# A change to a kernel

A Trainium2 kernel in raw Bass. Each change is traced through the code before it is run; then its result is given, and at the end why.

## The inputs

From the reference program:

~~~python
kernel_name = 'mk_gnn_ffn_d2_gnn_r16_70a71f'
~~~

The reference program's inputs, by name, type and shape:

~~~text
x: float32 [6250, 256]
src: int32 [100000]
dst: int32 [100000]
edge_attr_64: float32 [100000, 64]
L0_gnn_u: float32 [64, 128]
L0_gnn_W1: float32 [448, 512]
L0_gnn_b1: float32 [512]
L0_gnn_W2: float32 [512, 256]
L0_gnn_b2: float32 [256]
L0_ffn_Wr: float32 [256, 8]
L0_ffn_br: float32 [8]
L0_ffn_W1: float32 [8, 256, 512]
L0_ffn_b1: float32 [8, 512]
L0_ffn_W2: float32 [8, 512, 256]
L0_ffn_b2: float32 [8, 256]
L0_ffn_gamma: float32 [256]
L0_ffn_beta: float32 [256]
L1_gnn_W: float32 [256, 256]
L1_ffn_gate_w: float32 [256, 8]
L1_ffn_gate_b: float32 [8]
L1_ffn_w1: float32 [8, 256, 1024]
L1_ffn_b1: float32 [8, 1024]
L1_ffn_w2: float32 [8, 1024, 256]
L1_ffn_b2: float32 [8, 256]
~~~

## The kernel

This version passes the check below. Parts that the changes do not touch are left out, as marked.

~~~python
import concourse.bass as bass
from concourse import mybir
from contextlib import ExitStack
NODES, EDGES, D, DE, DG = 6250, 100000, 256, 64, 128
P = 125
T, ET = NODES // P, EDGES // P
GT = 2
G, N = T // GT, GT * P
EB = 10
B = ET // EB
K = 5
HID0, HID1, HID2 = 512, 512, 1024
E, CAP = 8, 977
# ... lines 14 to 42 left out
assert GA * NK >= KD
FARM = 131072.0
WN = 96
# ... lines 46 to 51 stand in the diff
NV = 4
NS = 4
FAR = 65536.0
# ... lines 55 to 68 left out
class Steps:
    def __init__(self, sem=None):
        self.sem, self.base, self.k = sem, 0, 0
    def up(self):
        self.k += 1
        return 1
    def value(self):
        return self.base + self.k
def in_turns(eng, steps, body, total, head, tail, unit, first=0):
    per = 0
    for g in range(first, first + head):
        had = steps.value()
        body(g)
        per = steps.value() - had
    start = steps.value()
    with eng.Fori((first + head) // unit, (total - tail) // unit) as i:
        for s in range(unit):
            g = i * unit + s
            steps.base, steps.k = start + (g - first - head) * per, 0
            body(g, s)
            assert steps.k == per
    steps.base, steps.k = start + (total - tail - first - head) * per, 0
    for g in range(total - tail, total):
        body(g)
# ... lines 93 to 99 left out
def build(nc, a, out):
# ... lines 101 to 103 left out
    with ctx:
        def sb(name, shape, dt=f32):
            return ctx.enter_context(nc.sbuf_tensor(name, shape, dt))
        def sem(name):
            return ctx.enter_context(nc.semaphore(name))
# ... lines 109 to 131 left out
        xh = sb("xh", [P, 2, GT, D])
        xTg = area("xTg", [128, 2, 2, N])
        yb = sb("yb", [P, 2, GT, D])
        wk_area = sb("wk", [P, 2 * GT * D])
        wk = wk_area[:, :].rearrange("p (s t d) -> p s t d", s=2, t=GT)
        ends = area("ends", [128, 2 * 8 * N])
        KEPT = 3 * ET
# ... lines 139 to 143 left out
        ident = sb("ident", [128, 128])
        before = sb("before", [P, P])
        ones_all = sb("ones", [128, P])
# ... lines 147 to 161 left out
        stat = sb("stat", [P, 2, GT, 6])
# ... lines 163 to 169 left out
        stat5 = sb("stat5", [P, 5, 6])
        mv5 = sb("mv5", [P, 5, 2])
        mv1 = sb("mv1", [P, T, 2])
# ... lines 173 to 176 left out
        dis = sb("dis", [P, T])
# ... lines 178 to 193 left out
        gw = sb("gw", [128, 2, E])
# ... lines 195 to 197 left out
        ps = ctx.enter_context(nc.psum_tensor("ps", [128, 8, 512], f32))
# ... lines 199 to 202 left out
        S, o = cut(big, P, o, 2 * EB * P)
# ... lines 204 to 206 left out
        S = S.rearrange("p (s t q) -> p s t q", s=2, t=EB)
# ... lines 208 to 271 left out
        h0_whole = ends[:, 0:2 * 8 * N].rearrange("p (s m n) -> p s m n", s=2, m=8)
        h0_lo = over("h0_lo", "ends", 0, [128, 2, 8, N])
# ... lines 274 to 276 left out
        h_row = wk_area[:, GT * D:2 * GT * D].rearrange("p (t d) -> p t d", t=GT)
# ... lines 278 to 281 left out
        accT = big[:, 0:2 * NB].rearrange("p (c n) -> p c n", c=2)
# ... lines 283 to 294 left out
        hT_flat = hT[:, :, :, :].rearrange("p s m n -> p (s m n)")
        h_in_r = over("h_in_r", "hT", 0, [128, 3, 2, D])
        dst_sel, o = cut(hT_flat, BR, 3 * 2 * D, 2 * 720)
        dst_sel = dst_sel.bitcast(bf16).rearrange("p (s q) -> p s q", s=2)
        kept_dst, o = cut(hT_flat, BR, o, KS)
        at_words, o = cut(hT_flat, 1, o, NHB)
        at_words = at_words.bitcast(i32)
        range_words, o = cut(hT_flat, 1, o, len(RANGES) + 1)
        range_words = range_words.bitcast(i32)
        assert o <= 4000
        kept_lo = xTg[:, :, :, :].rearrange("p a c n -> p (a c n)")[:, 0:KS]
        idx4 = idx_a[:, :, :].rearrange("p s (j k) -> p (s j) k", j=2)
        tab_in = ends[:, 2800:2800 + 2 * ND * TB + ND]
# ... lines 308 to 314 left out
        slot_token, slot_none, slot_from, slot_to = (wk_area[0:P, k * E * ST:(k + 1) * E * ST] for k in range(4))
        slot_from, slot_to = slot_from.bitcast(u32), slot_to.bitcast(u32)
        gate = big[0:P, 8240:8240 + 10 * T * E].rearrange("p (k q) -> p k q", k=10)
# ... lines 318 to 323 stand in the diff
        XE = -(-2 * ST * XW // 8) * 8
        assert XE + 2 * HID2 + 8 * D <= 8240
# ... lines 326 to 335 left out
        xT_hi = over("xT_hi", "xTg", 0, [128, 2, 2, N])
# ... lines 337 to 348 left out
        s_dve, s_pool = sem("dve_steps"), sem("pool_steps")
# ... lines 350 to 378 left out
        s_onto, s_offs, s_gk, s_pair, s_acc = sem("window_select_set"), sem("window_offsets_set"), [sem(f"half_block_gathered{i}") for i in range(4)], sem("window_sums_in_psum"), sem("window_sums_added")
        s_idx = sem("step_indices_set")
# ... lines 381 to 387 stand in the diff
        s_xe, s_wE = [sem(f"slot_rows_in{i}") for i in range(2)], [sem(f"wE_in{i}") for i in range(2)]
        s_t5, s_t5hi, s_t5lo = sem("slots_T_in_psum"), sem("slots_T_hi"), sem("slots_T_lo")
# ... lines 390 to 398 left out
        s_accT, ACCT = s_cmm, G
        s_upd, UPD = s_h0, 4 * G
        s_hplo, HPLO = s_h1, 2 * G
        s_endk, ENDK = s_raw, 32
        s_tabs, TABS = s_t1, G
# ... lines 404 to 418 left out
        def _(sp):
            steps = Steps()
# ... lines 421 to 432 left out
            def load_hidden(g, s=None):
                s = g % 2 if s is None else s
# ... lines 435 to 466 left out
            sp.dma_start(ends_kept, ends[0:P, 0:KEPT]).then_inc(s_kept, 16)
# ... lines 468 to 484 left out
            def store_h(g, s=None):
                if isinstance(g, int) and g == G - 2:
                    sp.wait_ge(s_oB, G)
                    sp.dma_start(ends[0:P, 0:KEPT], ends_kept).then_inc(s_back, 16)
# ... lines 489 to 532 left out
            def store_x3(g, s=None):
                s = g % 2 if s is None else s
                n = bass.ds(g * GT, GT)
                sp.wait_ge(s_upd, UPD + g + 1)
# ... lines 537 to 546 left out
            sp.wait_ge(s_upd, UPD + 1)
# ... lines 548 to 566 left out
        def _(act):
# ... lines 568 to 572 left out
            def low_column(b):
# ... lines 574 to 581 left out
                act.activation(to_row[k], pos[:, n], ACT.Copy).then_inc(s_col, 1)
# ... lines 583 to 597 left out
            act.dma_start(gw[:, :, :], a["L1_ffn_gate_w"].rearrange("(c p) e -> p c e", p=128)).then_inc(s_cst, 16)
# ... lines 599 to 611 left out
            def T0_copy(g, s):
                act.wait_ge(s_t0, g + 1)
                act.activation(xTg[:, s], ps[:, s, 0:2 * N].rearrange("p (c n) -> p c n", c=2), ACT.Copy).then_inc(s_t0e, 1)
# ... lines 615 to 640 left out
            def place_kept(c, part):
# ... lines 642 to 645 left out
                with act.Fori(*KEEP_PARTS[part]) as h:
                    first = act.value_load(first_words[0:1, bass.ds(c * TB + h, 1)], min_val=0, max_val=KD - CAPS[c])
                    first = nc.s_assert_within(first, 0, KD - CAPS[c], skip_runtime_bounds_check_because="a bucket starts at a tile of its chunk")
                    act.activation(to[:, :, bass.ds(h, 1), o_:o_ + CAPS[c]].rearrange("p c a k -> p c (a k)"), keep[:, :, bass.ds(first, CAPS[c])], ACT.Copy).then_inc(s_kset, 1)
# ... lines 650 to 661 left out
            def aT_copy(g, s):
                act.wait_ge(s_aT, g + 1)
                act.activation(aT[:, s], ps[0:DE, 6, s * N:(s + 1) * N], ACT.Copy).then_inc(s_aTe, 1)
# ... lines 665 to 697 left out
            def x_hi(g, s):
                if not (isinstance(g, int) and g < 2):
                    act.wait_ge(s_hB, g * 4 - 4)
                act.activation(xB_hi[:, s], xnT[:, :, bass.ds(g * N, N)], ACT.Copy).then_inc(s_xhi, 1)
            def T2_copy(g, s):
                act.wait_ge(s_t2, g + 1)
                act.activation(xTg[:, s], ps[:, 0, 0:2 * N].rearrange("p (c n) -> p c n", c=2), ACT.Copy).then_inc(s_t2e, 1)
# ... lines 705 to 713 left out
            def hidden0(g, s):
                def hi(i):
                    act.wait_ge(s_hBe, g * 4 + (i + 1))
                    act.activation(h_hi[:, s, 2 * i:2 * i + 2, :], h0_whole[:, s, 2 * i:2 * i + 2, :], ACT.Copy).then_inc(s_hBhi, 1)
# ... lines 718 to 727 left out
            def ln1_again(g, s):
                if not (isinstance(g, int) and g < 2):
                    act.wait_ge(s_yr, YR + g - 1)
                for t in range(GT):
                    n = bass.ds(g * GT + t, 1)
                    i_ = act.activation(yb[:, s, t, :], x[:, n, :].rearrange("p a d -> p (a d)"), ACT.Identity, bias=ln1_bias[:, n], scale=rstd1[:, n])
                i_.then_inc(s_z, 1)
            def ffn0(g, s=None):
                fixed = isinstance(g, int)
                s = g % 2 if s is None else s
# ... lines 738 to 751 left out
            for k in range(2):
                h = slice(k * HID1, (k + 1) * HID1)
                act.activation(wB1_hi[:, :, h], wB1[:, :, h], ACT.Copy).then_inc(s_wBhi, 1)
            x_hi(0, 0)
            for k in range(2):
                h = slice(4 * k, 4 * k + 4)
                act.activation(wB2_hi[:, h, :], wB2[:, h, :], ACT.Copy, scale=wcol[:, k:k + 1]).then_inc(s_wBhi, 1)
# ... lines 759 to 761 left out
            in_turns(act, steps, ffn0, G, 4, 3, 2)
# ... lines 763 to 765 left out
            def sources(hb, slot, gathers):
                if not (isinstance(hb, int) and hb < 4):
                    act.wait_ge(s_gk[slot], gathers * (16 * HW))
                act.activation(idx4[:, slot, :], src_f[:, bass.ds((HB0 + hb) * HW, HW)], ACT.Copy).then_inc(s_idx, 1)
# ... lines 770 to 777 left out
            def adjacency_copy(r, q, i):
                w, s = RANGES[r][0], q % 2
                act.wait_ge(s_adj, ADJ + q + 12 * i + 1)
# ... lines 781 to 790 stand in the diff
                    if not (isinstance(hb, int) and hb >= NHB):
                        select_nodes(hb, (m + 2) % 4)
# ... lines 793 to 800 left out
            def msg_copy(b, s=None):
                s = b % 2 if s is None else s
                act.wait_ge(s_mmm, b + 1)
                if not (isinstance(b, int) and b < 2):
# ... lines 805 to 814 stand in the diff
                for k in range(K):
                    for c in range(8):
# ... lines 817 to 827 stand in the diff
                act.activation(weight_piece(k, w1_hi[es], w2_hi[es]), weight_piece(k, w1E[:, es], w2E[:, es]), ACT.Copy).then_inc(s_whi, 1)
            def T5_hi(q, s):
                act.wait_ge(s_t5, q + 1)
                act.activation(xT_hi[:, s], ps[:, s, 0:2 * N].rearrange("p (c n) -> p c n", c=2), ACT.Copy).then_inc(s_t5hi, 1)
            def hidden5(q, s, es):
                fixed = isinstance(q, int)
                def hi(i):
                    act.wait_ge(s_h5e, q * 4 + (i + 1))
                    act.activation(h_hi[:, s, 2 * i:2 * i + 2, :], h_whole[:, 2 * i:2 * i + 2, :], ACT.Copy).then_inc(s_hhi, 1)
# ... lines 837 to 848 left out
            def expert(e, es=None):
                last = isinstance(e, int) and e == E - 1
                es = e % 2 if es is None else es
# ... lines 852 to 870 left out
            in_turns(act, steps, expert, E, 2, 2, 2)
        @block.gpsimd
        def _(pool):
            steps = Steps()
            nc.gpsimd.memset(ident[:, :], 0.0).then_inc(s_pool, steps.up())
            nc.gpsimd.memset(not_first[:, :], 0.0).then_inc(s_pool, steps.up())
            nc.gpsimd.memset(before[:, :], 0.0).then_inc(s_pool, steps.up())
            nc.gpsimd.memset(ones_all[:, :], 1.0).then_inc(s_pool, steps.up())
# ... lines 879 to 922 left out
            nc.gpsimd.tensor_tensor(dis[:, :], deg[:, :], neg_half[:, :], ALU.pow).then_inc(s_pool, steps.up())
            pool.wait_ge(s_pool, steps.value())
            nc.gpsimd.tensor_tensor(dis[:, :], dis[:, :], has[:, :], ALU.mult).then_inc(s_dis, 1)
# ... lines 926 to 929 left out
            def hidden0_lo(g, s, quarters):
                for i in quarters:
                    m = slice(2 * i, 2 * i + 2)
                    pool.wait_ge(s_hBhi, g * 4 + (i + 1))
                    nc.gpsimd.tensor_tensor(h0_lo[:, s, m, :], h0_whole[:, s, m, :], h_hi[:, s, m, :].bitcast(f32), ALU.subtract).then_inc(s_hBlo, 1)
            def h_lo_part(g):
                pool.wait_ge(s_hrow, g + 1)
                nc.gpsimd.tensor_tensor(h_part_r[:, :, 1], h_row, h_part_r[:, :, 0].bitcast(f32), ALU.subtract).then_inc(s_hplo, 1)
# ... lines 938 to 991 left out
            def hidden_lo(q, s):
                if not (isinstance(q, int) and q < 2):
                    pool.wait_ge(s_o5, q - 1)
                for i in range(4):
                    m = slice(2 * i, 2 * i + 2)
                    pool.wait_ge(s_hhi, q * 4 + (i + 1))
                    nc.gpsimd.tensor_tensor(h_lo[:, s, m, :], h_whole[:, m, :], h_hi[:, s, m, :].bitcast(f32), ALU.subtract).then_inc(s_hlo, 1)
# ... lines 999 to 1037 left out
        def _(dve):
            v = nc.vector
            st = Steps(s_dve)
            unsorted = Steps(s_dvf)
            def settle(c=st):
                dve.wait_ge(c.sem, c.value())
            def settle_fixed():
                settle()
                dve.nop(nofuse=True)
# ... lines 1047 to 1062 left out
            def positions(c):
# ... lines 1064 to 1067 left out
                total, full, rest, tiles, rows, starts = (bk_one[:, i:i + 1] for i in range(6))
# ... lines 1069 to 1091 left out
                v.tensor_tensor(bk_cnt, bk_ends[:, 1:TB + 1], bk_ends[:, 0:TB], ALU.subtract).then_inc(s_hist, 1)
# ... lines 1093 to 1101 left out
                v.scalar_tensor_tensor(tiles, rest, 0.0, full, ALU.is_gt, ALU.add).then_inc(s_dve, st.up())
                settle()
                v.tensor_scalar(rows, tiles, float(BR), None, ALU.mult).then_inc(s_hist, 1)
                dve.wait_ge(s_histp, 3 * c + 2)
                base = ps[0:P, 5, 64:64 + TB]
                v.scalar_tensor_tensor(base, ps[0:P, 5, 0:TB], -1.0 - FAR, bk_ends[:, 0:TB], ALU.add, ALU.subtract).then_inc(s_dve, st.up())
# ... lines 1108 to 1110 left out
                v.tensor_tensor(count, count, base.unsqueeze(2).to_broadcast([P, TB, n]), ALU.add).then_inc(s_dve, st.up())
# ... lines 1112 to 1143 left out
            v.tensor_scalar(step_off[:, 0:1], step_off[:, 0:1], 512.0 - PB * CW, float(CW), ALU.mult, ALU.add).then_inc(s_dve, st.up())
            settle()
            v.tensor_scalar(step_off[0:1, 0:1], step_off[0:1, 0:1], 0.0, None, ALU.mult).then_inc(s_dve, st.up())
# ... lines 1147 to 1163 stand in the diff
            for c in range(4, len(CB)):
                positions(c)
            dve.wait_ge(s_raw, 32)
# ... lines 1167 to 1172 left out
            for c in range(ND):
                b_ = EB * CFIRST[FIRST_OF[c]]
                v.tensor_scalar(windows[:, 2 * CFIRST[c]:2 * (CLAST[c] + 1)], dst_f[0:1, b_:b_ + 1].to_broadcast([1, 2 * CB[c]]),
# ... lines 1176 to 1185 left out
            v.tensor_tensor(not_dst.rearrange("p (b k) -> p b k", k=HW), ps[0:P, 3, 0:2 * B].unsqueeze(2).to_broadcast([P, 2 * B, HW]),
                            dst_f.rearrange("p (b k) -> p b k", k=HW), ALU.subtract).then_inc(s_dve, st.up())
# ... lines 1188 to 1195 left out
            def count_hot(q, s):
# ... lines 1197 to 1199 left out
                v.tensor_tensor(ohh[:, s], hi_near.unsqueeze(1).to_broadcast([P, CT, T]),
                                hi[:, n].unsqueeze(2).to_broadcast([P, CT, T]), ALU.is_equal).then_inc(s_dve, st.up())
                v.tensor_tensor(ohl[:, s], lo_near[0:P, 0:P].unsqueeze(1).to_broadcast([P, CT, P]),
                                lo[:, n].unsqueeze(2).to_broadcast([P, CT, P]), ALU.is_equal).then_inc(s_csel, 1)
            def ln0_rows(g, s=None):
                s = g % 2 if s is None else s
# ... lines 1206 to 1216 left out
            v.tensor_scalar(in_order[:, :], ps[0:1, 4, 16:17], bk_ge[0:1, 250:251], float(EDGES), ALU.subtract, ALU.is_equal).then_inc(s_sched, 1)
# ... lines 1218 to 1222 left out
            def sorted_hot(g, s=None, kept=True):
# ... lines 1224 to 1229 left out
                v.tensor_tensor(node_hot[:, s % 2], lo_near.unsqueeze(1).to_broadcast([BR, GA, BR]),
                                rows2[:, s, :, CW:CW + 1].to_broadcast([BR, GA, BR]), ALU.is_equal).then_inc(s_hot2, 1)
# ... lines 1232 to 1245 left out
            def rows_to_add(s, col, rows, done, c=st):
                v.tensor_tensor(SL, S[:, s], not_first[:, :].unsqueeze(1).to_broadcast([P, EB, P]), ALU.mult).then_inc(c.sem, c.up())
# ... lines 1248 to 1265 left out
            def ln_stats(rows, s, stat_, mv_, var_, ready, meanwhile=None):
                dve.nop(nofuse=True)
                for t in range(GT):
                    v.bn_stats(stat_[:, s, t, :], rows(t)).then_inc(s_dve, st.up())
# ... lines 1270 to 1272 left out
                for t in range(GT):
                    v.bn_aggr(mv_[:, s, t, :], stat_[:, s, t, :]).then_inc(s_dve, st.up())
# ... lines 1275 to 1291 left out
            def mlp(g, s=None):
# ... lines 1293 to 1298 left out
                xs = x[:, bass.ds(g * GT, GT), :]
                dve.wait_ge(s_o0, g + 1)
                v.tensor_tensor(yb[:, s], ps[0:P, 4 + s, :].rearrange("p (t d) -> p t d", t=GT),
                                b2A[:, :].unsqueeze(1).to_broadcast([P, GT, D]), ALU.add).then_inc(s_o0e, 1)
                dve.wait_ge(s_o0e, g + 1)
                v.tensor_tensor(xs, xs, yb[:, s], ALU.add).then_inc(s_dve, st.up())
# ... lines 1305 to 1307 left out
                v.tensor_copy(mv1[:, bass.ds(g * GT, GT), :], mv2[:, s]).then_inc(s_dve, st.up())
# ... lines 1309 to 1313 left out
            v.scalar_tensor_tensor(ln1_bias[:, :], mv1[:, :, 0:1].rearrange("p t a -> p (t a)"), -1.0, rstd1[:, :], ALU.mult, ALU.mult).then_inc(s_lnb, 1)
# ... lines 1315 to 1321 left out
            def less_max(dst, src_, n):
                v.tensor_reduce(rt[:, 9, 6:7], src_, AX, ALU.max).then_inc(s_dve, st.up())
                settle()
                v.tensor_scalar(dst, src_, rt[:, 9, 6:7], None, ALU.subtract).then_inc(s_e1, 1)
# ... lines 1326 to 1346 left out
            v.tensor_scalar(rt[:, 10, 0:2], rt[:, 13, 0:2], rt[:, 13, 0:1], None, ALU.subtract).then_inc(s_e1, 1)
# ... lines 1348 to 1356 left out
            def x_lo(g, s):
                dve.wait_ge(s_xhi, g + 1)
                v.tensor_tensor(xB_lo[:, s], xnT[:, :, bass.ds(g * N, N)], xB_hi[:, s].bitcast(f32), ALU.subtract).then_inc(s_xlo, 1)
            for k in range(2):
                h = slice(k * HID1, (k + 1) * HID1)
                dve.wait_ge(s_wBhi, k + 1)
                v.tensor_tensor(wB1_lo[:, :, h], wB1[:, :, h], wB1_hi[:, :, h].bitcast(f32), ALU.subtract).then_inc(s_wBlo, 1)
            x_lo(0, 0)
            for k in range(2):
                h = slice(4 * k, 4 * k + 4)
                dve.wait_ge(s_wBhi, k + 3)
                v.scalar_tensor_tensor(wB2_lo[:, h, :], wB2[:, h, :], wcol[:, k:k + 1], wB2_hi[:, h, :].bitcast(f32), ALU.mult, ALU.subtract).then_inc(s_wBlo, 1)
            x_lo(1, 1)
            x_lo(2, 0)
            def ffn0(g, s=None):
                fixed = isinstance(g, int)
                s = g % 2 if s is None else s
                xs = x[:, bass.ds(g * GT, GT), :]
# ... lines 1375 to 1386 left out
                v.tensor_tensor(xs, xs, wide(beta), ALU.add).then_inc(s_dve, st.up())
# ... lines 1388 to 1402 left out
                for t in range(GT):
                    i_ = v.tensor_scalar(xh[:, s, t, :], x[:, bass.ds(g * GT + t, 1), :].rearrange("p a d -> p (a d)"),
                                         mv2[:, s, t, 0:1], rstd2[:, s, t:t + 1], ALU.subtract, ALU.mult)
                i_.then_inc(s_x2, 1)
            in_turns(dve, st, ffn0, G, 2, 3, 2)
            def add_window(hb, s):
                word = dve.value_load(at_words[0:1, bass.ds(hb, 1)], min_val=0, max_val=NODES)
                word = nc.s_assert_within(word, 0, NODES, skip_runtime_bounds_check_because="a window starts at a node")
                rows = accT[:, :, bass.ds(word, WN)]
# ... lines 1412 to 1415 left out
            def add_range(r):
                w = RANGES[r][0]
                word = dve.value_load(range_words[0:1, r:r + 1], min_val=0, max_val=NB - w)
                word = nc.s_assert_within(word, 0, NB - w, skip_runtime_bounds_check_because="a range is set to end at NB at most")
                dve.wait_ge(s_prod, PROD + (r + 1) * TB)
                dve.wait_ge(s_acc, 16 * (r + 1) - (r < len(RANGES) - 1))
                for c in range(2):
                    rows = accT[:, c, bass.ds(word, w)]
# ... lines 1424 to 1426 left out
            def select_edges(r, h, q, i):
# ... lines 1428 to 1431 left out
                v.tensor_tensor(node_sel[:, s, 0:n, :], near[:, 0:BR].unsqueeze(1).to_broadcast([BR, n, BR]),
                                kept_lo[:, bass.ds(h * n + KEPT_AT[r], n)].unsqueeze(2).to_broadcast([BR, n, BR]), ALU.is_equal)
                v.tensor_tensor(dst_sel[:, s, 0:n * w].rearrange("p (k w) -> p k w", w=w), near[:, 0:w].unsqueeze(1).to_broadcast([BR, n, w]),
                                dst_rel[:, bass.ds(h * n + REL_AT[r], n)].unsqueeze(2).to_broadcast([BR, n, w]), ALU.is_equal).then_inc(s_dsel2, 1)
# ... lines 1436 to 1442 left out
            sorted_ = Steps(s_tabs)
            sorted_.base = TABS
# ... lines 1445 to 1450 stand in the diff
                    v.tensor_scalar(range_words[0:1, r:r + 1], base[0:1, :], float(off), None, ALU.add).then_inc(s_tabs, sorted_.up())
                    v.tensor_scalar(less_base[:, r:r + 1], base, -1.0, -(FARM + off + 1.0), ALU.mult, ALU.add).then_inc(s_tabs, sorted_.up())
                for k, (r, c) in enumerate(MADD):
                    v.tensor_tensor(to_rel[k], tab_in[:, c * TB:(c + 1) * TB].unsqueeze(2).to_broadcast([BR, TB, CAPS[c]]),
                                    iota_f[:, 0:CAPS[c]].unsqueeze(1).to_broadcast([BR, TB, CAPS[c]]), ALU.is_gt).then_inc(s_tabs, sorted_.up())
                settle(sorted_)
                for k, (r, c) in enumerate(MADD):
                    v.tensor_scalar(to_rel[k], to_rel[k], FARM, less_base[:, r:r + 1], ALU.mult, ALU.add).then_inc(s_tabs, sorted_.up())
                settle(sorted_)
                for k, (r, c) in enumerate(MADD):
                    o_ = sum(CAPS[j] for j in RANGES[r][1] if j < c)
                    n = STEP_TILES[r]
                    v.tensor_tensor(dst_rel[:, REL_AT[r]:REL_AT[r] + TB * n].rearrange("p (h k) -> p h k", h=TB)[:, :, o_:o_ + CAPS[c]],
                                    kept_dst[:, KEPT_AT[r]:KEPT_AT[r] + TB * n].rearrange("p (h k) -> p h k", h=TB)[:, :, o_:o_ + CAPS[c]],
                                    to_rel[k], ALU.add).then_inc(s_tabs, sorted_.up())
                settle(sorted_)
                for r in range(len(RANGES)):
                    select_edges(r, 0, r * TB, 0)
                    if r:
                        add_range(r - 1)
# ... lines 1471 to 1484 stand in the diff
                    xs = x[:, n, :].rearrange("p a d -> p (a d)")
                    i_ = v.scalar_tensor_tensor(xs, acc[:, n, :].rearrange("p a d -> p (a d)"), dis[:, n], xs, ALU.mult, ALU.add)
                i_.then_inc(s_upd, 1)
            def msg_select(b, s, turn):
                c = unsorted
# ... lines 1490 to 1496 left out
                v.tensor_tensor(S[:, s], rowb[:, s], col.unsqueeze(2).to_broadcast([P, EB, P]), ALU.is_equal).then_inc(c.sem, c.up())
                settle(c)
                rows_to_add(s, col, idx_b[:, s, :], s_dsel, c)
            def sum_tables(g, s, turn):
                c = unsorted
                dve.wait_ge(s_drow[s], turn * (16 * K) + 16 * (B // 2))
                for k in range(1, K):
                    o_ = acc[:, bass.ds(g * GT, GT), :] if k == K - 1 else yb[:, s]
                    v.tensor_tensor(o_, tab[:, s, 0] if k == 1 else yb[:, s], tab[:, s, k], ALU.add).then_inc(
# ... lines 1506 to 1510 left out
            v.memset(big[:, 0:2 * NB], 0.0).then_inc(s_dve, st.up())
            settle()
# ... lines 1513 to 1519 stand in the diff
                by_turns(msg_select, (0, B), unsorted)
                by_turns(sum_tables, (0, G - 1), unsorted)
# ... lines 1522 to 1529 stand in the diff
                v.tensor_tensor(o_, i0, i1, op).then_inc(s_dve, st.up())
                settle()
# ... lines 1532 to 1536 left out
                settle()
            def per_token(k):
                return g50[:, k, :].unsqueeze(2).to_broadcast([P, T, E])
# ... lines 1540 to 1549 stand in the diff
            red(g50[:, 0, :], gate3[:, 0], ALU.max)
            v.tensor_tensor(gate3[:, 1], gate3[:, 0], per_token(0), ALU.subtract).then_inc(s_gate, 1)
            dve.wait_ge(s_e1x, 4)
            red(g50[:, 1, :], gate3[:, 1], ALU.add)
            red(g50[:, 2, :], gate3[:, 1], ALU.max)
# ... lines 1555 to 1557 left out
            tt(gate3[:, 2], gate3[:, 1], per_token(2), ALU.is_ge)
            ts(gate3[:, 3], gate3[:, 2], -float(E), float(E), ALU.mult, ALU.add)
            tt(gate3[:, 4], gate3[:, 3], per_expert(e_iota[:, :]), ALU.add)
            red(g50[:, 4, :], gate3[:, 4], ALU.min)
            v.tensor_tensor(gate3[:, 5], per_expert(e_iota[:, :]), per_token(4), ALU.is_equal).then_inc(s_gate, 1)
# ... lines 1563 to 1567 left out
            for e in range(E):
                v.tensor_tensor_scan(gate3[:, 9, :, e], gate3[:, 8, :, e], gate3[:, 7, :, e], 0.0, ALU.mult, ALU.add).then_inc(s_dve, st.up())
            settle()
            tt(gate3[:, 9], gate3[:, 9], gate3[:, 7], ALU.subtract)
            tt(gate3[:, 9], gate3[:, 9], gate3[:, 6], ALU.add)
            tt(gate3[:, 9], gate3[:, 9], gate3[:, 5], ALU.mult)
            red(g50[:, 5, :], gate3[:, 9], ALU.add)
            ts(g50[:, 6, :], g50[:, 5, :], float(CAP), None, ALU.is_lt)
            ts(tile_end, e_iota[:, :], float(P), None, ALU.mult)
            tt(gate3[:, 9], g50[:, 5, :].unsqueeze(2).to_broadcast([P, T, ST]), tile_end.unsqueeze(1).to_broadcast([P, T, ST]), ALU.is_ge)
            red(g50[:, 7, :], gate3[:, 9], ALU.add)
# ... lines 1579 to 1582 left out
            tt(g50[:, 11, :], g50[:, 9, :], g50[:, 6, :], ALU.mult)
            v.tensor_scalar(g50[:, 12, :], n_iota[:, :], 1.0, None, ALU.add).then_inc(s_gate, 1)
            dve.wait_ge(s_gate, 4)
            for c in range(T // EB):
# ... lines 1587 to 1590 left out
                v.tensor_tensor(hi_, lo_iota[:, 1:1 + E * ST].unsqueeze(1).to_broadcast([P, EB, E * ST]),
                                g50[:, 11, n].unsqueeze(2).to_broadcast([P, EB, E * ST]), ALU.is_equal).then_inc(s_dve, st.up())
                v.tensor_tensor(lo_, lo_iota[:, 0:P].unsqueeze(1).to_broadcast([P, EB, P]),
                                g50[:, 10, n].unsqueeze(2).to_broadcast([P, EB, P]), ALU.is_equal).then_inc(s_dve, st.up())
                settle()
                v.tensor_tensor(hi_, hi_, g50[:, 12, n].unsqueeze(2).to_broadcast([P, EB, E * ST]), ALU.mult).then_inc(s_hot, 1)
# ... lines 1597 to 1603 left out
            def split_weights(e, es, k):
                piece = weight_piece(k, w1E[:, es], w2E[:, es])
                dve.wait_ge(s_whi, e * 4 + (k + 1))
                v.tensor_tensor(weight_piece(k, w1_lo[:, es], w2_lo[:, es]), piece, weight_piece(k, w1_hi[es], w2_hi[es]).bitcast(f32),
                                ALU.subtract).then_inc(s_wlo, 1)
            def T5_lo(q, s):
                dve.wait_ge(s_t5hi, q + 1)
                v.tensor_tensor(xT_lo[:, s], ps[:, s, 0:2 * N].rearrange("p (c n) -> p c n", c=2), xT_hi[:, s].bitcast(f32), ALU.subtract).then_inc(s_t5lo, 1)
# ... lines 1612 to 1618 left out
            def expert_out(e, es=None):
                fixed = isinstance(e, int)
                es = e % 2 if es is None else es
                for j in range(QE):
# ... lines 1623 to 1641 left out
                    v.tensor_tensor(r[:, 0], ps[0:P, 4 + s, :].rearrange("p (t d) -> p t d", t=GT),
                                    b2E[:, es, :].unsqueeze(1).to_broadcast([P, GT, D]), ALU.add).then_inc(s_dve, st.up())
# ... lines 1644 to 1673 left out
        def _(pe):
            steps = Steps()
            mm, tr = nc.tensor.matmul, nc.tensor.transpose
# ... lines 1677 to 1697 left out
            mm(ps[:, 3, 0:2 * B], ones[0:1, 0:1].to_broadcast([1, 128]), windows[:, :], start=True, stop=True).then_inc(s_schp, 1)
# ... lines 1699 to 1873 left out
            in_turns(pe, steps, ffn0, G, 4, 3, 2)
# ... lines 1875 to 1896 left out
            def products(r, q, i, first=False, last=False):
                w, s, slot = RANGES[r][0], q % 2, q % 3
                pe.wait_ge(s_adje, ADJE + q + 12 * i + 1)
                pe.wait_ge(s_hin[slot], HIN[slot] + 16 * (q // 3 + 1) + 64 * i)
                for c in range(2):
# ... lines 1902 to 1907 stand in the diff
                        q = r * TB + k + 1
# ... lines 1909 to 1914 stand in the diff
                    if r:
                        pe.wait_ge(s_radd, RADD + r)
                    turns(pe, r, sum_turn)
                    products(r, r * TB + TB - 1, 0, last=True)
            def sums_T(g, s):
                if g >= 2:
# ... lines 1921 to 1927 stand in the diff
                for j in range(2):
                    pe.wait_ge(s_gk[2 * s + j], turns * (16 * HW))
                if not first:
                    pe.wait_ge(s_mcp, b)
# ... lines 1932 to 1942 stand in the diff
                msg_sums(0, 0, 1, first=True)
                msg_sums(1, 1, 1)
                with pe.Fori(1, B // 2) as i:
# ... lines 1946 to 1973 stand in the diff
            for c in range(T // EB):
                pe.wait_ge(s_hot, c + 1)
# ... lines 1976 to 1979 left out
            def T5(q, s):
# ... lines 1981 to 1983 left out
                for t in range(GT):
                    for c in range(2):
                        i_ = tr(ps[:, s, c * N + t * P:c * N + (t + 1) * P], xh[:, s, t, c * 128:(c + 1) * 128], ident[0:P, 0:P])
# ... lines 1987 to 2012 left out
            def expert(e, es=None):
                last = isinstance(e, int) and e == E - 1
                es = e % 2 if es is None else es
# ... lines 2016 to 2048 left out
~~~

## The check

Each version is built for the chip and then run in the instruction-level simulator with its race detector on. The run must end, and the outputs must be finite and agree with the reference within bounds. A version can fail by a data race, a semaphore race, a deadlock, NaN or inf, wrong values, a read of memory that it has not written, or a refusal by the build. The simulator fills memory that was never written with NaN and refuses most reads of bytes that still belong to an earlier tile. The race detector takes semaphore waits and drains, with what follows from them, as order. Queue order serves between TensorE's matmuls and transposes, except in the row-tile case below; on another engine it does not order a compute instruction's write after an earlier compute instruction's read, whatever the distance. It also counts as data races, when nothing orders them, two engines on one PSUM bank and 32-partition quadrant, reads included; two matmuls from different row tiles of one tiling mode into one bank and quadrant; and two Pool instructions in which different Q7 cores both read or both write the same 16 partitions, the cores being counted from each operand's start partition. A wait on an engine's compute instruction covers its earlier compute instructions. Most reads of SBUF or PSUM bytes last written under another tensor's name are refused, padding included.

## Change 1, to the kernel above

~~~diff
--- before.py
+++ after.py
@@ -46,6 +46,7 @@
 HB0 = 2 * DB
 NHB = 2 * B - HB0
 NB = NODES + 128
+IW = 128 + E
 FIRST_OF_RANGE = tuple(min(r for r in range(len(RANGES)) if c in RANGES[r][1]) for c in range(ND))
 MADD = tuple((r, c) for r in range(len(RANGES)) for c in RANGES[r][1])
 WP = GA // 2
@@ -318,6 +319,11 @@
         gate3 = gate.rearrange("p k (t e) -> p k t e", t=T)
         g50 = xg[:, :, :, :].rearrange("p s t d -> p (s t d)")[:, 0:16 * T].rearrange("p (k t) -> p k t", k=16)
         prob = row3[:, :, PROB - D]
+        acc_gate = wk_area[0:P, 0:2 * T * E].rearrange("p (t c e) -> p t c e", t=T, c=2)
+        x_gate = yb[:, :, :, :].rearrange("p s t d -> p (s t d)")[:, 0:T * E]
+        x_now = xh[:, 0, 0, :]
+        xT1 = ends[:, KEPT:KEPT + 2 * P].rearrange("p (c n) -> p c n", c=2)
+        id_gw = hT_flat[:, 3608:3608 + 2 * IW].rearrange("p (c n) -> p c n", c=2)
         tile_end, gate_sum = g50[:, 14, 0:E], g50[:, 15, 0:E]
         from_idx = idx_a[:, :, 0:ST]
         out_idx = idx_b[:, :, 0:ST]
@@ -381,7 +387,7 @@
         s_dvf, s_branch, s_fzd, s_fs = sem("dve_steps_unsorted"), sem("branch_zeros_set"), sem("node_tables_zeroed"), sem("node_tables_summed")
         s_drow = [sem(f"dst_rows_then_tables_in{i}") for i in range(2)]
         s_mt = [sem(f"msg_scattered{k}") for k in range(K)]
-        s_v3, s_r3, s_t3, s_t3e, s_l3 = sem("ln3_var"), sem("ln3_rstd"), sem("x3_T_in_psum"), sem("x3_T_in_sbuf"), sem("gate_in_psum")
+        s_v3, s_r3, s_t3, s_t3e, s_l3 = sem("ln3_var"), sem("ln3_rstd"), sem("x_T_in_psum"), sem("x_T_in_sbuf"), sem("gate_parts_set")
         s_gate, s_grk = sem("gate_args_probs_onehot_slots"), sem("gate_ranks_then_tokens_in_psum")
         s_rows, s_prob = [sem(f"x3_rows_written{i}") for i in range(2)], sem("probabilities_written")
         s_hot, s_from = sem("slot_onehots_set"), sem("slot_indices_set")
@@ -781,10 +787,27 @@
                 if not (isinstance(i, int) and q + 12 * i < 2):
                     act.wait_ge(s_prod, PROD + q + 12 * i - 1)
                 act.activation(adj[:, s, 0:w], ps[:, 2 + s, 0:w], ACT.Copy).then_inc(s_adje, 1)
+            def gate_tile(w):
+                act.wait_ge(s_t3, w + 1)
+                if not (isinstance(w, int) and w == 0):
+                    act.activation(x_gate[:, bass.ds(w * E - E, E)], ps[0:P, 7, 2 * P:2 * P + E], ACT.Copy)
+                if not (isinstance(w, int) and w == T - 1):
+                    act.activation(x_now, x[:, bass.ds(w + 1, 1), :].rearrange("p a d -> p (a d)"), ACT.Copy)
+                i_ = act.activation(xT1, ps[:, 7, 0:2 * P].rearrange("p (c n) -> p c n", c=2), ACT.Copy)
+                i_.then_inc(s_t3e, 1)
+            def last_gate_tile():
+                act.wait_ge(s_t3, T + 1)
+                act.activation(x_gate[:, (T - 1) * E:T * E], ps[0:P, 7, 2 * P:2 * P + E], ACT.Copy)
             def copy_turn(r, i):
                 for m in range(4):
                     for k in range(3 * m, 3 * m + 3):
                         adjacency_copy(r, r * TB + k + 1, i)
+                    w = r * 16 + i * 4 + m - 1
+                    if r < 3 or (r == 3 and isinstance(i, int) and w < T):
+                        if not (isinstance(w, int) and w < 0):
+                            gate_tile(w)
+                    elif r == 3 and isinstance(w, int) and w == T:
+                        last_gate_tile()
                     hb = r * 16 + i * 4 + m + 2
                     if not (isinstance(hb, int) and hb + 1 >= NHB):
                         sources(hb + 1, (m + 3) % 4, r * 4 + i + (m + 3) // 4)
@@ -805,10 +828,20 @@
                     for k in range(K):
                         act.wait_ge(s_mt[k], 16 * EB // K * (b - 1))
                 act.activation(ms[:, s].rearrange("p (h t) d -> p h (t d)", h=5), ps[0:P, 0:5, :], ACT.Copy).then_inc(s_mcp, 1)
+            def acc_gate_copy(g, s=None):
+                s = g % 2 if s is None else s
+                act.wait_ge(s_accT, ACCT + g + 1)
+                act.activation(acc_gate[:, bass.ds(g * GT, GT)], ps[0:P, 2 * s:2 * s + 2, 0:2 * IW].rearrange("p t (c n) -> p t c n", c=2)[:, :, :, 128:IW], ACT.Copy).then_inc(s_l3, 1)
+            def gate_copy(g, s=None):
+                s = g % 2 if s is None else s
+                act.wait_ge(s_t3, g + 1)
+                act.activation(xTg[:, s], ps[:, 2 + s, 0:2 * N].rearrange("p (c n) -> p c n", c=2), ACT.Copy).then_inc(s_t3e, 1)
             act.wait_ge(s_sched, 1)
             act.wait_ge(s_back, 64)
             with act.If_eq(act.to_reg(act.value_load(in_order[0:1, 0:1], min_val=0, max_val=1)), 1):
+                act.activation(x_now, x[:, 0, :], ACT.Copy).then_inc(s_t3e, 1)
                 in_order_copies()
+                in_turns(act, Steps(), acc_gate_copy, G, 2, 1, 2)
             with act.Else():
                 act.wait_ge(s_branch, 1)
                 z2 = hT[0:P, 0, :, :].rearrange("p m n -> p (m n)")
@@ -817,11 +850,7 @@
                         act.dma_start(node_sum[k].rearrange("(p t) d -> p (t d)", p=P)[:, c * 1632:(c + 1) * 1632], z2[:, 0:1632]).then_inc(s_fzd, 16)
                 in_turns(act, steps, msg_copy, B, 2, 2, 2)
                 act.wait_ge(s_fzd, 16 * 8 * K)
-            def gate_copy(g, s=None):
-                s = g % 2 if s is None else s
-                act.wait_ge(s_t3, g + 1)
-                act.activation(xTg[:, s], ps[:, 2 + s, 0:2 * N].rearrange("p (c n) -> p c n", c=2), ACT.Copy).then_inc(s_t3e, 1)
-            in_turns(act, steps, gate_copy, G, 4, 3, 2)
+                in_turns(act, Steps(), gate_copy, G, 4, 3, 2)
             act.wait_ge(s_gate, 1)
             act.activation(gate[:, 1, :], gate[:, 1, :], ACT.Exp).then_inc(s_e1x, 1)
             def split_weights(e, es, k):
@@ -1147,17 +1176,18 @@
             settle()
             for c in range(4):
                 positions(c)
-            def x_stats(b, s=None):
+            def x_stats(b, s=None, c=st):
                 tiles = b * 5
                 dve.nop(nofuse=True)
                 for t in range(5):
-                    v.bn_stats(stat5[:, t, :], x[:, bass.ds(tiles + t, 1), :].rearrange("p a d -> p (a d)")).then_inc(s_dve, st.up())
-                settle_fixed()
+                    v.bn_stats(stat5[:, t, :], x[:, bass.ds(tiles + t, 1), :].rearrange("p a d -> p (a d)")).then_inc(c.sem or s_dve, c.up())
+                settle(c)
+                dve.nop(nofuse=True)
                 for t in range(5):
-                    v.bn_aggr(mv5[:, t, :], stat5[:, t, :]).then_inc(s_dve, st.up())
-                settle()
-                v.tensor_copy(mv1[:, bass.ds(tiles, 5), :], mv5[:, :, :]).then_inc(s_dve, st.up())
-                settle()
+                    v.bn_aggr(mv5[:, t, :], stat5[:, t, :]).then_inc(c.sem or s_dve, c.up())
+                settle(c)
+                v.tensor_copy(mv1[:, bass.ds(tiles, 5), :], mv5[:, :, :]).then_inc(c.sem or s_dve, c.up())
+                settle(c)
             dve.wait_ge(s_x, 16 * (T // EB))
             in_turns(dve, st, x_stats, T // 5, 2, 0, 2)
             v.tensor_scalar(rstd1[:, :], mv1[:, :, 1:2].rearrange("p t a -> p (t a)"), EPS, None, ALU.add).then_inc(s_v0, 1)
@@ -1445,6 +1475,9 @@
             def in_order_sums():
                 v.tensor_copy(near[:, 0:2 * P], iota_f[:, :]).then_inc(s_tabs, sorted_.up())
                 v.tensor_scalar(near[:, 2 * P:4 * P], iota_f[:, :], 2.0 * P, None, ALU.add).then_inc(s_tabs, sorted_.up())
+                for c in range(2):
+                    v.tensor_copy(id_gw[:, c, 0:128], ident[:, :]).then_inc(s_tabs, sorted_.up())
+                    v.tensor_copy(id_gw[:, c, 128:IW], gw[:, c, :]).then_inc(s_tabs, sorted_.up())
                 v.tensor_copy(at_words, windows[0:1, HB0:2 * B]).then_inc(s_tabs, sorted_.up())
                 for r, (w, chunks, off) in enumerate(RANGES):
                     base = tab_in[:, 2 * ND * TB + chunks[0]:2 * ND * TB + chunks[0] + 1]
@@ -1471,14 +1504,27 @@
                     turns(dve, r, select_turn)
                 add_window(NHB - 1, (NHB - 1) % 2)
                 add_range(len(RANGES) - 1)
+            def ln3_stats(g, s):
+                dve.wait_ge(s_upd, UPD + g + 1)
+                dve.nop(nofuse=True)
+                for t in range(GT):
+                    v.bn_stats(stat[:, s, t, :], x[:, bass.ds(g * GT + t, 1), :].rearrange("p a d -> p (a d)")).then_inc(s_tabs, sorted_.up())
+                settle(sorted_)
+                dve.nop(nofuse=True)
+                for t in range(GT):
+                    v.bn_aggr(mv1[:, g * GT + t, :], stat[:, s, t, :]).then_inc(s_tabs, sorted_.up())
+            def x3_stats(b, s=None):
+                x_stats(b, s, unsorted)
             def add_sums(g, s=None):
                 s = g % 2 if s is None else s
-                dve.wait_ge(s_accT, ACCT + g + 1)
+                dve.wait_ge(s_l3, g + 1)
                 for t in range(GT):
                     n = bass.ds(g * GT + t, 1)
-                    xs = x[:, n, :].rearrange("p a d -> p (a d)")
-                    i_ = v.scalar_tensor_tensor(xs, ps[0:P, s, t * D:(t + 1) * D], dis[:, n], xs, ALU.mult, ALU.add)
+                    xs = x[:, n, :].rearrange("p a (c d) -> p (a c) d", c=2)
+                    i_ = v.scalar_tensor_tensor(xs, ps[0:P, 2 * s + t, 0:2 * IW].rearrange("p (c n) -> p c n", c=2)[:, :, 0:128], dis[:, n], xs, ALU.mult, ALU.add)
                 i_.then_inc(s_upd, 1)
+                if not (isinstance(g, int) and g == 0):
+                    ln3_stats(g - 1, 1 - s)
             def add_rows(g, s=None):
                 for t in range(GT):
                     n = bass.ds(g * GT + t, 1)
@@ -1513,7 +1559,10 @@
             dve.wait_ge(s_back, 64)
             with dve.If_eq(dve.to_reg(dve.value_load(in_order[0:1, 0:1], min_val=0, max_val=1)), 1):
                 in_order_sums()
-                in_turns(dve, Steps(), add_sums, G, 2, 1, 2)
+                for g in range(G):
+                    add_sums(g, g % 2)
+                ln3_stats(G - 1, (G - 1) % 2)
+                settle(sorted_)
             with dve.Else():
                 dve.wait_ge(s_hrow, G)
                 v.memset(hT[:, 0, :, :], 0.0).then_inc(s_branch, 1)
@@ -1522,8 +1571,12 @@
                 sum_tables(G - 1, 0, G // 2 + 1)
                 dve.wait_ge(s_fs, G)
                 in_turns(dve, Steps(), add_rows, G, 2, 1, 2)
-            dve.wait_ge(s_upd, UPD + G)
-            in_turns(dve, st, x_stats, T // 5, 2, 0, 2)
+                dve.wait_ge(s_upd, UPD + G)
+                in_turns(dve, unsorted, x3_stats, T // 5, 2, 0, 2)
+                v.memset(acc_gate, 0.0).then_inc(unsorted.sem, unsorted.up())
+                dve.wait_ge(s_l3, G)
+                v.tensor_copy(x_gate, ps[0:P, 6, 0:T * E]).then_inc(unsorted.sem, unsorted.up())
+                settle(unsorted)
             v.tensor_scalar(rstd1[:, :], mv1[:, :, 1:2].rearrange("p t a -> p (t a)"), EPS, None, ALU.add).then_inc(s_v3, 1)
             v.tensor_copy(row3[:, :, 0:1], mv1[:, :, 0:1]).then_inc(s_dve, st.up())
             def tt(o_, i0, i1, op):
@@ -1540,10 +1593,12 @@
             def per_expert(r):
                 return r.unsqueeze(1).to_broadcast([P, T, E])
             dve.wait_ge(s_l3, G)
-            v.tensor_copy(gate_sum, ps[0:P, 7, 0:E]).then_inc(s_dve, st.up())
-            settle()
+            v.tensor_copy(gate_sum, ps[0:P, 5, 0:E]).then_inc(s_dve, st.up())
+            tt(gate3[:, 6], acc_gate[:, :, 0, :], acc_gate[:, :, 1, :], ALU.add)
+            tt(gate3[:, 6], gate3[:, 6], dis[:, :].unsqueeze(2).to_broadcast([P, T, E]), ALU.mult)
+            tt(gate3[:, 2], x_gate.rearrange("p (t e) -> p t e", t=T), gate3[:, 6], ALU.add)
             tt(gate3[:, 1], row3[:, :, 0:1].to_broadcast([P, T, E]), per_expert(gate_sum), ALU.mult)
-            tt(gate3[:, 0], ps[0:P, 6, 0:T * E].rearrange("p (t e) -> p t e", t=T), gate3[:, 1], ALU.subtract)
+            tt(gate3[:, 0], gate3[:, 2], gate3[:, 1], ALU.subtract)
             dve.wait_ge(s_r3, 1)
             tt(gate3[:, 0], gate3[:, 0], row3[:, :, 1:2].to_broadcast([P, T, E]), ALU.mult)
             tt(gate3[:, 0], gate3[:, 0], per_expert(gb[:, :]), ALU.add)
@@ -1902,6 +1957,19 @@
                     for k in range(2):
                         i_ = mm(ps[:, c, 0:w], h_in_r[:, slot, k, c * 128:(c + 1) * 128], adj[:, s, 0:w], start=(first and k == 0), stop=(last and k == 1))
                 i_.then_inc(s_prod, 1)
+            def gate_tile(w):
+                fixed = isinstance(w, int)
+                pe.wait_ge(s_t3e, w + 1)
+                if not (fixed and w == 0):
+                    for c in range(2):
+                        i_ = mm(ps[0:P, 7, 2 * P:2 * P + E], xT1[:, c, :], gw[:, c, :], start=(c == 0), stop=(c == 1))
+                if not (fixed and w == T):
+                    for c in range(2):
+                        i_ = tr(ps[:, 7, c * P:(c + 1) * P], x_now[:, c * 128:(c + 1) * 128], ident[0:P, 0:P])
+                i_.then_inc(s_t3, 1)
+            def gate_sums():
+                for c in range(2):
+                    mm(ps[0:P, 5, 0:E], ones_all[:, :], gw[:, c, :], start=(c == 0), stop=(c == 1))
             def sum_turn(r, i):
                 for m in range(4):
                     for k in range(3 * m, 3 * m + 3):
@@ -1909,6 +1977,9 @@
                         adjacency(r, q, i)
                         products(r, q - 1, i, first=(isinstance(i, int) and i == 0 and k == 0))
                     window_sums(r * 16 + i * 4 + m, m, r * 4 + i + 1)
+                    w = r * 16 + i * 4 + m
+                    if r < 3 or (r == 3 and isinstance(i, int) and w <= T):
+                        gate_tile(w)
             def in_order_sums():
                 for r in range(len(RANGES)):
                     adjacency(r, r * TB, 0)
@@ -1921,7 +1992,7 @@
                     pe.wait_ge(s_upd, UPD + g - 1)
                 for t in range(GT):
                     for c in range(2):
-                        i_ = tr(ps[0:P, s, t * D + c * 128:t * D + (c + 1) * 128], accT[:, c, g * N + t * P:g * N + (t + 1) * P], ident[:, :])
+                        i_ = mm(ps[0:P, 2 * s + t, c * IW:(c + 1) * IW], accT[:, c, g * N + t * P:g * N + (t + 1) * P], id_gw[:, c, :], start=True, stop=True)
                 i_.then_inc(s_accT, 1)
             def msg_sums(b, s, turns, first=False):
                 pe.wait_ge(s_dsel, b + 1)
@@ -1932,11 +2003,29 @@
                 for i in range(EB):
                     i_ = mm(ps[0:P, i // 2, (i % 2) * D:(i % 2 + 1) * D], S[:, s, i, :], mg[:, s, i, :], start=True, stop=True)
                 i_.then_inc(s_mmm, 1)
+            def T3(g, s):
+                pe.wait_ge(s_upd, UPD + g + 1)
+                if not (isinstance(g, int) and g < 2):
+                    pe.wait_ge(s_t3e, g - 1)
+                for t in range(GT):
+                    for c in range(2):
+                        i_ = tr(ps[:, 2 + s, c * N + t * P:c * N + (t + 1) * P], x[:, g * GT + t, c * 128:(c + 1) * 128], ident[0:P, 0:P])
+                i_.then_inc(s_t3, 1)
+            def gate_mm(g):
+                s = g % 2
+                if g < G - 1:
+                    T3(g + 1, 1 - s)
+                pe.wait_ge(s_t3e, g + 1)
+                for t in range(GT):
+                    for c in range(2):
+                        i_ = mm(ps[0:P, 6, (g * GT + t) * E:(g * GT + t + 1) * E], xTg[:, s, c, t * P:(t + 1) * P], gw[:, c, :], start=(c == 0), stop=(c == 1))
+                i_.then_inc(s_l3, 1)
             pe.wait_ge(s_hrow, G)
             with pe.If_eq(pe.to_reg(pe.value_load(in_order[0:1, 0:1], min_val=0, max_val=1)), 1):
                 in_order_sums()
                 pe.wait_ge(s_acc, NHB)
                 pe.wait_ge(s_radd, RADD + len(RANGES))
+                gate_sums()
                 for g in range(G):
                     sums_T(g, g % 2)
             with pe.Else():
@@ -1946,28 +2035,10 @@
                     msg_sums(i * 2, 0, i + 1)
                     msg_sums(i * 2 + 1, 1, i + 1)
                 pe.wait_ge(s_mcp, B)
-            def T3(g, s):
-                pe.wait_ge(s_upd, UPD + g + 1)
-                if not (isinstance(g, int) and g < 2):
-                    pe.wait_ge(s_t3e, g - 1)
-                for t in range(GT):
-                    for c in range(2):
-                        i_ = tr(ps[:, 2 + s, c * N + t * P:c * N + (t + 1) * P], x[:, g * GT + t, c * 128:(c + 1) * 128], ident[0:P, 0:P])
-                i_.then_inc(s_t3, 1)
-            def gate_mm(g):
-                s = g % 2
-                if g < G - 1:
-                    T3(g + 1, 1 - s)
-                pe.wait_ge(s_t3e, g + 1)
-                for t in range(GT):
-                    for c in range(2):
-                        i_ = mm(ps[0:P, 6, (g * GT + t) * E:(g * GT + t + 1) * E], xTg[:, s, c, t * P:(t + 1) * P], gw[:, c, :], start=(c == 0), stop=(c == 1))
-                i_.then_inc(s_l3, 1)
-            for c in range(2):
-                mm(ps[0:P, 7, 0:E], ones_all[:, :], gw[:, c, :], start=(c == 0), stop=(c == 1))
-            T3(0, 0)
-            for g in range(G):
-                gate_mm(g)
+                gate_sums()
+                T3(0, 0)
+                for g in range(G):
+                    gate_mm(g)
             pe.wait_ge(s_gate, 3)
             mm(ps[0:P, 2, 0:T * E], before[:, :], gate[:, 5, :], start=True, stop=True)
             mm(ps[0:P, 3, 0:T * E], ones[:, :], gate[:, 5, :], start=True, stop=True).then_inc(s_grk, 1)
~~~

### Trace

1. The hunks in order.
- `IW = 128 + E` = 136.
- New views: `acc_gate` (`wk_area` 0:800), `x_gate` (`yb` 0:400), `x_now` (`xh[:, 0, 0, :]`), `xT1` (`ends` 2400:2650), `id_gw` (`hT_flat` 3608:3880).
- Semaphores `s_t3`, `s_t3e`, `s_l3` get new names only.
- ACT: `gate_tile` and `last_gate_tile` inside `copy_turn`; bank 7, `s_t3`, `s_t3e`.
- ACT: `acc_gate_copy` reads banks 0 to 3 and raises `s_l3`; a first `x_now` copy; `gate_copy` moves into the Else branch.
- DVE: `x_stats` takes a counter `c`.
- DVE: `id_gw` is filled from `ident` and `gw`.
- DVE: `ln3_stats`; `add_sums` waits on `s_l3` and reads bank `2 * s + t`.
- DVE: `add_sums` unrolled; the Else branch fills `acc_gate` and `x_gate`.
- DVE: `gate_sum` comes from bank 5; the logits come from `x_gate` and `acc_gate`.
- PE: `gate_tile` (bank 7), `gate_sums` (bank 5), `sums_T` as matmuls on `id_gw`; `T3` and `gate_mm` move into Else.

2. Counts on `s_t3` and `s_t3e` in the sorted branch. The ACT pre-copy makes `s_t3e` 1. PE `gate_tile(0)` waits for 1, transposes and makes `s_t3` 1. ACT `gate_tile(0)` waits for 1 and makes `s_t3e` 2, which PE `gate_tile(1)` needs. PE runs w = 0 to 50 (r = 3, i = 0, m ≤ 2), so `s_t3` ends at 51 = T + 1, the value `last_gate_tile` waits for. ACT runs w = -1 (skipped) to 49, then w = 50 at r = 3, m = 3. PE `gate_tile(50)` needs `s_t3e` 51 = 1 + 50. The counts agree provided `turns` passes i = 0 as an int, as `first=(isinstance(i, int) and i == 0 and k == 0)` implies; `turns` is left out.

3. Can the ping-pong lock up against the adjacency chain? PE at position m = w needs ACT `gate_tile(w - 1)`, which ACT issues after its three `adjacency_copy` of position w. Those need PE `adjacency` calls of position w and `products` two steps back, all issued before PE `gate_tile(w)`. ACT `gate_tile(w - 1)` needs only PE position w - 1. No cycle forms in the printed lines.

4. Bank 7 between PE and ACT. ACT raises `s_t3e` on the `xT1` copy, its last instruction, which covers the `x_gate` and `x_now` copies. PE writes bank 7 only after `pe.wait_ge(s_t3e, w + 1)`, and ACT reads only after `act.wait_ge(s_t3, w + 1)`. The two alternate strictly. The gate matmul with `start=True` clears the bank's bits, and its second matmul follows directly, so the sum is right. Whether `window_sums` or `select_nodes` use bank 7 is in lines left out.

5. Overwrites of `x_now` and `xT1`. ACT `gate_tile(w)` writes both after `s_t3` reaches w + 1, raised by the PE instruction that ends the reads of `x_now` (tile w) and `xT1` (tile w - 1). At w = 49 the `x_now` copy is skipped, so `x[:, 50]` is never touched; inside the loop w + 1 ≤ 48. The first write to `x_now` needs `x` final and the old `xh` readers done; it follows `act.wait_ge(s_back, 64)`, and one `s_back` increment follows `sp.wait_ge(s_oB, G)`. The rest of that chain is left out.

6. Address ranges. `xT1` starts at KEPT = 3 × 800 = 2400 and ends at 2650, below `tab_in` at 2800. `id_gw` spans 3608:3880, under 4000; the end of `range_words` depends on `KS`, which is left out. `id_gw` is written by DVE through `hT_flat` and counted on `s_tabs`; the following `settle(sorted_)` precedes `add_range`, which PE awaits by `s_radd` before `sums_T`. The write is ordered before the read.

7. `last_gate_tile` carries no increment. Its write of `x_gate` is covered by the later `acc_gate_copy` increments on `s_l3`, which DVE awaits up to G. Its read of `ps[0:P, 7, 250:258]` is followed by no printed PE write to bank 7 in this branch, since `gate_sums` moved to bank 5.

8. Banks 0 to 3 in `sums_T`. Group g writes banks 2s and 2s + 1, columns 0:272. ACT reads them after `s_accT` reaches ACCT + g + 1; DVE reads them after `dve.wait_ge(s_l3, g + 1)`; PE reuses them at g + 2 after `s_upd` ≥ UPD + g + 1. For g = 0 the banks are 0, 1; g = 1 uses 2, 3; g = 24 uses 0, 1 after `add_sums(22)`. ACT on group g + 1 and DVE on group g sit on different banks. Each matmul has `start=True, stop=True`; the second clears bits, not data. Earlier readers of banks 0 to 3 are behind `s_radd` and, through `products`, `s_adje`.

9. `gate_sums` in bank 5 has no increment; `sums_T(0)` follows on PE and its chain reaches DVE by `s_l3`. It is issued after `s_acc` and `s_radd`. Which bank the window sums used is not printed.

10. `acc_gate` overlaps `h_row` (`wk_area` 512:1024) in 512:800. ACT writes it after `s_accT`, which follows `pe.wait_ge(s_hrow, G)` and all `products`. The last Pool read of `h_row` in `h_lo_part` feeds the stored h that `products` loads; the link lines are left out.

11. `ln3_stats` on DVE: does `stat[:, s]` get rewritten safely? `ln3_stats(g)` does `bn_stats`, `settle(sorted_)`, then `bn_aggr` with no settle. `ln3_stats(g + 1)` uses the other slot and its settle covers `bn_aggr(g)`. `ln3_stats(g + 2)` writes slot s after that settle. The read of `x` follows `dve.wait_ge(s_upd, UPD + g + 1)`. The final `settle(sorted_)` precedes the reads of `mv1`. The waits dropped from the common path, `s_upd` to UPD + G and the `x_stats` settles, are replaced in this branch by those in the `ln3_stats` calls and the final `settle(sorted_)`.

12. `s_tabs` counts: four more increments in `in_order_sums`, taken into `sorted_`. A wait by another engine on `s_tabs` at a fixed value would shift; no such wait is printed.

13. The logits. `tt` settles after each op, so `gate_sum` is covered by the first `tt`. `accT` holds the 256 features as two chunks, so `accT.T @ gw` summed over c, times `dis`, plus `x @ gw` equals the gate of `x + dis · acc`. `x_gate` reads `x` before `add_sums` writes it: ACT copies precede `s_l3`. One PSUM input per DVE op holds. `x_gate` in `yb` and `g50` in `xg` are different names; whether they share bytes is left out.

14. `c.sem or s_dve` asks the truth value of a semaphore object; the Trainium skill does not say how the builder treats it, so no verdict rests there. In Else, `x_gate` is copied after `dve.wait_ge(s_l3, G)` and after `sum_tables` has left `yb`.

15. No certain fault appears in the printed lines. The riskiest new access is the sharing of bank 7 during the window loop, closed by `pe.wait_ge(s_t3e, w + 1)` and `act.wait_ge(s_t3, w + 1)`. Open risks are an unprinted user of bank 7 or 5 and the reused SBUF ranges. The forecast is a pass.

Verdict before the run: it passes the check (chance of passing: 64 in 100).

### Result

The version passed the check. It also gave the right result on a Trainium2 chip.

## Why change 1 passed

A near version failed with a data race:

~~~text
PsumBankConflict: PSUM bank conflict (core 0): Activation READ(ps) and the earlier DVE READ(ps) both use PSUM bank 0, partitions 0-31, and nothing orders them: the earlier instruction is DVE instruction #2120 and engine Activation is only synchronized with DVE instructions through #2119.
[cut]
~~~

From that version to this one:

~~~diff
--- before.py
+++ after.py
@@ -1518,5 +1518,5 @@
             def add_sums(g, s=None):
                 s = g % 2 if s is None else s
-                dve.wait_ge(s_accT, ACCT + g + 1)
+                dve.wait_ge(s_l3, g + 1)
                 for t in range(GT):
                     n = bass.ds(g * GT + t, 1)
@@ -1991,5 +1991,4 @@
                 if g >= 2:
                     pe.wait_ge(s_upd, UPD + g - 1)
-                    pe.wait_ge(s_l3, g - 1)
                 for t in range(GT):
                     for c in range(2):
~~~

The weakest place is banks 0 to 3 after `sums_T`, which now have two readers. ACT's `acc_gate_copy` reads columns 128:136 and 264:272 of banks `2 * s` and `2 * s + 1`; DVE's `add_sums` reads columns 0:128 and 136:264 of the same banks. The deciding rule is in the check and in the Trainium skill, "PSUM — Partial Sum Buffer": two engines on one bank and quadrant collide, read against read and at disjoint columns too. Message and page agree.

`dve.wait_ge(s_l3, g + 1)` puts DVE behind the ACT copy of group g, which itself follows `s_accT`. The near version had `dve.wait_ge(s_accT, ACCT + g + 1)`, the wait ACT also uses, so both engines were released by one increment. Its message names an Activation read and a DVE read of bank 0, partitions 0-31, likely `acc_gate_copy` and the t = 0 instruction of `add_sums` in group 0.

The same line makes the removed `pe.wait_ge(s_l3, g - 1)` unnecessary: `pe.wait_ge(s_upd, UPD + g - 1)` is met by `add_sums(g - 2)`, which already waited for `s_l3` ≥ g - 1. The near version on a chip: not run.

The trace in hindsight. Step 8 decided it: it placed DVE's read behind `dve.wait_ge(s_l3, g + 1)` and PE's reuse behind `s_upd`, though without stating that two reads collide. Step 15 ranked bank 7 riskiest; the near version broke at bank 0. Steps 2, 4, 5, 6, 7, 9, 10, 12 and 13 rested partly on left-out lines: `turns`, other users of banks 5 and 7, the `s_back` chain, `KS`, `s_radd`, the `h_row` link, `s_tabs` waits, `xg`. The pass settles these for the branch the inputs take, and settles that `c.sem or s_dve` in step 14 builds. Which branch ran is not printed; no run is shown to cover both.

To carry over. When a change gives a PSUM bank a second reading engine, check that one reader is ordered after the other, by a wait on its increment or by what follows from other waits and drains; both waiting only on the same matmul's increment leaves them unordered, even at disjoint columns.
